# A change to a kernel

A Trainium2 kernel in raw Bass. Each change is traced through the code before it is run; then its result is given, and at the end why.

## The inputs

From the reference program:

~~~python
kernel_name = 'mk_audio_tower_d1_tok_audfeat1024_r4_4cb25a'
~~~

The reference program's inputs, by name, type and shape:

~~~text
x: float32 [32, 375, 256]
L0_tok_Wv: float32 [256, 256]
L0_tok_bv: float32 [256]
L0_tok_Wo: float32 [256, 256]
L0_tok_bo: float32 [256]
L0_tok_decay_w: float32 [32]
L0_attn_wq: float32 [256, 256]
L0_attn_bq: float32 [256]
L0_attn_wk: float32 [256, 256]
L0_attn_bk: float32 [256]
L0_attn_wv: float32 [256, 256]
L0_attn_bv: float32 [256]
L0_attn_wo: float32 [256, 256]
L0_attn_bo: float32 [256]
L0_ffn_router_w: float32 [256, 16]
L0_ffn_wg_r: float32 [16, 256, 64]
L0_ffn_wu_r: float32 [16, 256, 64]
L0_ffn_wd_r: float32 [16, 64, 256]
L0_ffn_wg_s: float32 [2, 256, 128]
L0_ffn_wu_s: float32 [2, 256, 128]
L0_ffn_wd_s: float32 [2, 128, 256]
~~~

## The kernel

This version passes the check below. Parts that the changes do not touch are left out, as marked.

~~~python
from contextlib import ExitStack
import concourse.bass as bass
from concourse import mybir
F32 = mybir.dt.float32
F32R = mybir.dt.float32r
BF16 = mybir.dt.bfloat16
I32 = mybir.dt.int32
U32 = mybir.dt.uint32
ALU = mybir.AluOpType
ACT = mybir.ActivationFunctionType
AX = mybir.AxisListType
P = 128
# ... lines 13 to 56 left out
def attention_phase(nc, sem, sh, front, experts, h2_dram, x_sorted, y_sorted, pages_cleared,
                    x, tok_Wv, tok_bv, tok_Wo, tok_bo, decay_w, wq, bq, wk, bk, wv, bv, wo, bo):
    S, D, NT, T, B = sh.S, sh.D, sh.NT, sh.T, sh.B
# ... lines 60 to 67 left out
    with ExitStack() as ctx:
        def sb(name, shape, dt=F32):
            return ctx.enter_context(nc.sbuf_tensor(name, shape, dt))
        bank = [ctx.enter_context(nc.psum_tensor(f"bank{i}", [P, BANK], F32)) for i in range(8)]
        bank_max, bank_exp = bank[0:3], bank[3:5]
        bank_pv = bank[5]
        bank_dense = bank[6:8]
        ident = sb("ident", [P, P])
        own_row = sb("own_row", [P, 2, P], BF16)
        causal = sb("causal", [P, 2, 4, P], BF16)
# ... lines 78 to 115 left out
        sums = sb("sums", [P, S])
# ... lines 117 to 145 left out
        even_kept = sem("even_kept")
# ... lines 147 to 164 left out
        row = flat1[0:1, 2304:2304 + P + BAND]
# ... lines 166 to 172 left out
        one = resid[0][0:1, 2, 0:1]
# ... lines 174 to 178 left out
        with nc.Block() as block:
# ... lines 180 to 225 left out
            def _(eng):
                eng.memset(row, 0.0).then_inc(row_set, 1)
                eng.memset(ident[:, :], 0.0).then_inc(zeroed, 1)
                eng.memset(causal[:, :, :, :], 0.0).then_inc(zeroed, 1)
                eng.memset(own_row[:, :, :], 0.0).then_inc(zeroed, 1)
# ... lines 231 to 233 left out
                for c in range(2):
                    rows = slice(64 * c, 64 * c + 64)
                    eng.wait_ge(idents, 1 + 4 * c)
                    for h in range(2):
                        eng.affine_select(out=own_row[rows, h, :], in_=own_row[rows, h, :],
                                          compare_op=ALU.not_equal, fill=1.0, base=64 * h, pattern=[[-1, P]],
                                          channel_multiplier=1).then_inc(idents, 1)
                        eng.affine_select(out=causal[rows, h, :, :], in_=causal[rows, h, :, :],
# ... lines 242 to 251 left out
            def _(eng):
# ... lines 253 to 268 left out
                for _ in range(9):
                    eng.matmul(bank[6][:, 0:BANK], own_row[:, 0, :], causal[:, 0, :, :], start=True, stop=True)
# ... lines 271 to 329 left out
        class Step:
            def __init__(self, b, i, first_dense):
# ... lines 332 to 336 left out
                self.attend = 0 <= self.real < B
                self.finish = 0 <= self.real - 1 < B
# ... lines 339 to 342 left out
            def names(b):
                mix, front, maxima, attend, finish = (0 <= b + d < B for d in (3, 2, 1, 0, -1))
                return (["hid0", "hid1"] * front + ["val0"] * maxima
                        + ["nT0", "nT1", "q0", "q1", "k0", "k1"] * front
                        + ["out0", "out1"] * finish + ["conv0", "conv1"] * mix + ["val1"] * maxima)
            def at(self, stage_shift, per, c):
                return (self.b + stage_shift) * per + c + self.i * (2 * per)
# ... lines 350 to 375 left out
        MAX_UNITS = [(0, (0, 1, 2, 3)), (1, (0, 1)), (1, (2, 3)), (2, (0,)), (2, (1,)), (2, (2,)), (2, (3,))]
        EXP_UNITS = [(2, (0, 1, 2, 3)), (1, (0, 1)), (1, (2, 3)), (0, (0,)), (0, (1,)), (0, (2,)), (0, (3,))]
        KEYS_OF = [P, 2 * P, S]
# ... lines 379 to 384 left out
        with nc.Block() as block:
            @block.tensor
            def _(eng):
# ... lines 388 to 415 left out
                                          band[0:kk, 0:n], start=(t == 0), stop=(t == NT - 1),
                                          skip_group_check=True)
                    close(last)
                def by_token(st, name, tiles, lhs, rhs):
                    ps = open_bank(st, name)
                    for n, t in enumerate(tiles):
                        tok = slice(t * P, t * P + T[t])
                        last = split_rows(ps, ps[0:T[t], n * D:(n + 1) * D],
                                          [([lhs[0][:, k, tok], lhs[1][:, k, tok]],
                                            [rhs[0][:, k, :], rhs[1][:, k, :]]) for k in range(2)], n == 0)
                    close(last)
                def hid_rows(st, n):
                    if n == 0:
                        eng.wait_ge(dense_read, st.read_before("conv1"))
                    by_token(st, f"hid{n}", [(0, 1), (2,)][n], mixed, w_mix)
                def normed_T(st, j):
                    ps = open_bank(st, f"nT{j}")
                    if j == 0:
                        eng.wait_ge(normed_done, st.at(2, NT, NT))
                    for t in range(NT):
                        last = eng.transpose(ps[:, t * P:t * P + T[t]], normed[0:T[t], t, j * P:(j + 1) * P],
                                             ident[0:T[t], 0:T[t]])
                    close(last)
                def query_key(st, name, j, w):
                    ps = open_bank(st, f"{name}{j}")
                    if name == "q" and j == 0:
                        par, k = st.product("nT1")
                        eng.wait_ge(dense_read, k + 1)
                    src = nT[st.b % 2]
                    close(split_product(ps[:, 0:S], [([w[0][:, k, j * P:(j + 1) * P], w[1][:, k, j * P:(j + 1) * P]],
                                                      [src[0][:, k, :], src[1][:, k, :]]) for k in range(2)]))
                def values(st, n):
                    by_token(st, f"val{n}", [(0, 1), (2,)][n], nT[(st.b + 1) % 2], w_v)
                def out_rows_(st, n):
                    if n == 0:
                        eng.wait_ge(attn_done, st.at(-1, 2, 2))
                    by_token(st, f"out{n}", [(0, 1), (2,)][n], attnT, w_o)
                def open_max(st, g, u):
                    n = g * UNITS + u
                    if u == 0 and g % 2 == 0:
                        eng.wait_ge(rows_loaded[(st.b + 1) % 2][g // 2], st.turn(1, 208, 208))
                    if not (st.b + 1 == 0 and isinstance(st.i, int) and n < 3):
                        eng.wait_ge(max_taken, st.at(1, GROUPS * UNITS, n + 1 - units_since_same_bank(n)))
                def scores_for_max(st, g, u, m):
                    ps = max_bank(g * UNITS + u)
                    t, heads = MAX_UNITS[u]
                    q, k = q_rows[(st.b + 1) % 2], k_rows[(st.b + 1) % 2]
                    w = KEYS_OF[t]
                    rows, slot = slice(64 * (g % 2), 64 * (g % 2) + 64), 4 * (g // 2) + heads[m]
                    last = eng.matmul(ps[0:T[t], m * w:(m + 1) * w], q[rows, slot, t * P:t * P + T[t]],
                                      k[rows, slot, 0:w], start=False, stop=(m == len(heads) - 1),
                                      skip_group_check=True)
                    if m == len(heads) - 1:
                        last.then_inc(max_scores, 1)
                def hide_later_keys(g, u):
                    ps = max_bank(g * UNITS + u)
                    t, heads = MAX_UNITS[u]
                    w, d, m = KEYS_OF[t], T[t], len(heads)
                    rows = slice(64 * (g % 2), 64 * (g % 2) + 64)
                    for h in (1, 0):
                        part, first = min(64, d - 64 * h), 64 * h
                        dst = ps[0:d, 0:m * w].rearrange("q (m w) -> q m w", w=w)[:, :, t * P + first:t * P + d]
                        group = slice(rows.start, rows.start + part)
                        eng.matmul(dst, own_row[group, h, 0:d], causal[group, h, 0:m, first:d],
                                   start=(h == 1), stop=False, skip_group_check=True)
                def open_exp(st, g, u):
                    n = g * UNITS + u
                    if u == 0 and g % 2 == 0:
                        eng.wait_ge(max_loaded[st.b % 2][g // 2], st.turn(0, 64, 64))
                    if not (st.b == 0 and isinstance(st.i, int) and n < 2):
                        eng.wait_ge(exp_done, st.at(0, GROUPS * UNITS, n - 1))
                def scores_for_exp(st, g, u, m):
                    ps = bank_exp[(g * UNITS + u) % 2]
                    t, heads = EXP_UNITS[u]
                    q, k = q_rows[st.b % 2], k_rows[st.b % 2]
                    w = CUT[t]
                    c, slot = 1 - g % 2, 4 * (g // 2) + heads[m]
                    last = eng.matmul(ps[0:T[t], m * w:(m + 1) * w],
                                      k[64 * c:64 * c + 64, slot, t * P:t * P + T[t]],
                                      q[64 * c:64 * c + 64, slot, t * P:S],
# ... lines 496 to 501 stand in the diff
                        hide_later_keys(g, u)
                    if st.attend:
# ... lines 504 to 509 stand in the diff
                def products_with_values(st, g, shift, t):
                    par = (st.b + shift) % 2
                    e = 1 - g % 2
                    if g == 0 and t == 0:
                        eng.wait_ge(dense_read, st.read_before("val1"))
                    if t == 0 and not (st.b + shift == 0 and isinstance(st.i, int) and g == 0):
                        eng.wait_ge(odd_kept if g % 2 else even_kept, st.at(shift, 2, g // 2 + g % 2))
                    if t == 0:
                        eng.wait_ge(probs_masked, st.at(shift, GROUPS * NT, g * NT + NT))
                    kk = T[t]
                    for j in range(4):
                        last = eng.matmul(bank_pv[32 * j:32 * j + 32, t * P:S],
                                          val[par][0:kk, t, 4 * (g // 2) + j, 32 * e:32 * e + 32],
                                          probs[g % 2][0:kk, j, OFF[t]:OFF[t] + CUT[t]],
                                          start=(t == 0), stop=(t == NT - 1),
                                          tile_position=(0, 32 * j), skip_group_check=True)
                    if t == NT - 1:
                        last.then_inc(pv_done, 1)
                def spin(count):
                    for _ in range(count):
                        eng.matmul(bank_pv[:, 0:BANK], own_row[:, 0, :], causal[:, 0, :, :], start=True, stop=True)
                def step(st):
                    opening = isinstance(st.i, int)
                    for n in range(GROUPS * UNITS):
                        g, u = divmod(n, UNITS)
# ... lines 535 to 541 stand in the diff
                        if u == 4:
                            for t in range(NT):
                                if g == 0 and st.finish:
                                    products_with_values(st, 3, -1, t)
                                if g > 0 and st.attend:
                                    products_with_values(st, g - 1, 0, t)
                        if n == 7 and st.maxima:
                            values(st, 0)
                        if n == 9 and st.front:
                            normed_T(st, 0)
                            normed_T(st, 1)
                        if n in (13, 15) and st.front:
                            query_key(st, "q", (13, 15).index(n), w_q)
# ... lines 555 to 560 stand in the diff
                            conv(st, (24, 27).index(n))
# ... lines 562 to 568 stand in the diff
            @block.scalar
            def _(eng):
                def take_hi(st, name, dst, rows=P, bias=None):
                    par, k = st.product(name)
                    eng.wait_ge(dense_done, k + 1)
                    src = bank_dense[par][0:rows, 0:S]
                    if bias is None:
                        ins = eng.activation(dst, src, ACT.Copy)
                    else:
                        ins = eng.activation(dst, src, ACT.Identity, bias=bias)
                    ins.then_inc(dense_hi, 1)
                def normalise(st):
                    eng.wait_ge(shift_done, st.at(2, 1, 1))
                    for t in range(NT):
                        eng.activation(normed[0:T[t], t, :], hid[st.b % 2][0:T[t], t, :], ACT.Identity,
                                       bias=shift_by[0:T[t], t:t + 1], scale=rstd[0:T[t], t:t + 1])\
                            .then_inc(normed_done, 1)
                def keep(st, g, shift):
                    half, e = g // 2, 1 - g % 2
                    if not (isinstance(st.i, int) and st.b + shift == 0 and half == 0):
                        eng.wait_ge(joined, st.at(shift, 2, half))
                    eng.wait_ge(pv_done, st.at(shift, GROUPS, g + 1))
                    eng.activation(sum_of[e][:, :], bank_pv[:, 0:S], ACT.Copy, scale=strip_half[:, 1 - e:2 - e])
                    eng.activation(attn_of[e][:, :], bank_pv[:, 0:S], ACT.Copy, scale=strip_half[:, e:e + 1])\
                        .then_inc(odd_kept if e else even_kept, 1)
                def exps(st, g, u):
                    n = g * UNITS + u
                    if u == 0 and not (isinstance(st.i, int) and st.b == 0 and g < 2):
                        eng.wait_ge(pv_done, st.at(0, GROUPS, g - 1))
                    if isinstance(st.i, int) and st.b == 0 and (g, u) == (1, 0):
                        eng.wait_ge(w_o_split, 1)
                    eng.wait_ge(exp_scores, st.at(0, GROUPS * UNITS, n + 1))
                    t, heads = EXP_UNITS[u]
                    w = CUT[t]
                    first = heads[0]
                    eng.activation(probs[g % 2][0:T[t], first:first + len(heads), OFF[t]:OFF[t] + w],
                                   bank_exp[n % 2][0:T[t], 0:len(heads) * w].rearrange("k (m w) -> k m w", w=w),
                                   ACT.Exp).then_inc(exp_done, 1)
                def clear_pages(st, rows):
                    cleared = rows.rearrange("r d -> (r d)").rearrange("(b p a c) -> b p a c", b=B, p=P, a=2)
                    eng.dma_start(cleared[st.b + 2 * st.i],
                                  zeros[:, :].rearrange("p (a c) -> p a c", a=1).broadcast_to([P, 2, FILL]))\
                        .then_inc(pages_cleared, 16)
                def first_key_rows(st, half):
                    if half == 0:
                        _, k = st.product("k1")
                        eng.wait_ge(dense_read, k + 1)
                        eng.wait_ge(rows_cleared, 2)
                    for c in range(2):
                        for n, part in enumerate((0, 1, 0)):
                            eng.dma_start(k_rows[0][ROWS[c] + 16 * n:ROWS[c] + 16 * n + 16, 4 * half:4 * half + 4, :]
                                          .bitcast(F32),
                                          k_flat[part][64 * half:64 * half + 64, c, :].bitcast(F32)
                                          ).then_inc(rows_loaded[0][half], 16)
                def step(st):
                    opens = isinstance(st.i, int) and st.b == -2
                    for n in range(GROUPS * UNITS):
                        g, u = divmod(n, UNITS)
                        if opens and n in (20, 27):
                            first_key_rows(st, (20, 27).index(n))
                        if st.attend:
                            exps(st, g, u)
                        if n == 14 and st.attend:
                            clear_pages(st, x_sorted)
                        if n == 16 and st.attend:
                            clear_pages(st, y_sorted)
                        if n == 5 and st.finish:
                            keep(st, 3, -1)
                        if n == 7 and st.front:
                            normalise(st)
                        if st.front and n in (9, 10):
                            take_hi(st, f"nT{n - 9}", nT[st.b % 2][0][:, n - 9, :])
                        if n in (11, 18) and st.attend:
                            keep(st, (11, 18).index(n), 0)
                        if st.front and n == 13:
                            if not (isinstance(st.i, int) and st.b == -2):
                                for h in range(2):
                                    eng.wait_ge(rows_loaded[(st.b + 1) % 2][h], st.turn(1, 208, 208))
                        if st.front and n in (13, 15):
                            j = (13, 15).index(n)
# ... lines 649 to 655 left out
                        if n == 25 and st.attend:
# ... lines 657 to 659 left out
            def _(eng):
# ... lines 661 to 663 left out
                def take_lo(st, name, dst, hi, rows=P, bias=None):
                    par, k = st.product(name)
                    eng.wait_ge(dense_hi, st.hi_at + [m for m in HI if m in st.dense].index(name) + 1)
                    src = bank_dense[par][0:rows, 0:S]
# ... lines 668 to 673 left out
                def maxima(st, g, u):
                    n = g * UNITS + u
                    eng.wait_ge(max_scores, st.at(1, GROUPS * UNITS, n + 1))
                    t, heads = MAX_UNITS[u]
                    hf, e = g // 2, g % 2
                    w = KEYS_OF[t]
# ... lines 680 to 735 left out
                def gather_sums(st, half, shift, piece):
# ... lines 737 to 740 left out
                    else:
                        if piece == 1:
                            eng.wait_ge(sums_ready, st.at(shift, 2, half + 1))
                        cols = slice((piece - 1) * (S // 4), piece * (S // 4))
                        eng.reciprocal(recip[:, cols], sums[:, cols]).then_inc(recip_done, 1)
                def step(st):
                    for n in range(GROUPS * UNITS):
                        g, u = divmod(n, UNITS)
                        if st.finish and n == 25:
# ... lines 750 to 754 left out
                        if st.finish and n == 21:
# ... lines 756 to 762 left out
                        if n == 4 and st.attend:
# ... lines 764 to 769 left out
                        if st.finish and n in HALF_1_AT:
# ... lines 771 to 778 left out
                        if st.attend and n in HALF_0_AT:
# ... lines 780 to 797 left out
            def _(eng):
# ... lines 799 to 816 left out
                def normalise(st, half, shift):
                    if shift == 0:
                        if st.finish:
# ... lines 820 to 831 left out
                def join(st, half, shift):
# ... lines 833 to 835 left out
                    eng.wait_ge(even_kept, st.at(shift, 2, half + 1))
# ... lines 837 to 840 left out
                def residual(st):
                    par = (st.b + 1) % 2
                    eng.wait_ge(dense_read, st.read_before("hid1"))
                    if st.finish:
# ... lines 845 to 855 left out
                def step(st):
# ... lines 857 to 860 left out
                    for g in range(GROUPS):
                        if st.attend:
                            for t in reversed(range(NT)):
                                mask(st, g, t)
                        if g == 0 and st.finish:
                            join(st, 1, -1)
                        if g == 1 and st.finish:
                            normalise(st, 1, -1)
                        if g == 1 and st.attend:
# ... lines 870 to 872 left out
                    if st.attend:
# ... lines 874 to 876 left out
            def _(eng):
# ... lines 878 to 890 left out
                def rows(st, half, name):
# ... lines 892 to 898 left out
                    if st.attend and name == "q":
# ... lines 900 to 906 left out
                    if name == "q":
                        at, slots = MAX_ROW, slice(4 * half, 4 * half + 4)
# ... lines 909 to 935 left out
                def step(st):
                    if st.attend:
# ... lines 938 to 940 left out
                    if st.front:
                        rows(st, 0, "q")
                        if not opening(st):
                            rows(st, 0, "k")
                    if st.maxima:
                        max_rows(st, 0, 1)
                    if st.finish:
# ... lines 948 to 950 left out
                    if st.front:
                        rows(st, 1, "q")
                        if not opening(st):
                            rows(st, 1, "k")
# ... lines 955 to 966 left out
    def at(self, shift, per=1, c=0):
        return (self.b + shift) * per + c + self.i * (self.unroll * per)
    def turn(self, shift, ring, per, c=0):
        return ((self.b + shift) // ring) * per + c + self.i * (self.unroll // ring * per)
def routing_phase(nc, sem, sh, experts, routed, base, h2_dram, x_sorted, route_dram, page_dram):
# ... lines 972 to 983 left out
    def group_rows(rows):
        whole = rows[0:FULL * TILES * P, :].rearrange("(g p t) f -> g p t f", p=P, t=TILES)
        rest = rows[FULL * TILES * P:, :].rearrange("(p t) f -> p t f", t=REST)
# ... lines 987 to 993 left out
    with ExitStack() as ctx:
        def sb(name, shape, dt=F32):
            return ctx.enter_context(nc.sbuf_tensor(name, shape, dt))
        bank = [ctx.enter_context(nc.psum_tensor(f"rbank{i}", [P, BANK], F32)) for i in range(8)]
# ... lines 998 to 1002 left out
        earlier = sb("earlier", [P, P], BF16)
# ... lines 1004 to 1103 left out
        with nc.Block() as block:
            @block.tensor
            def _(eng):
# ... lines 1107 to 1123 left out
                def split_product(out, w, c, st, shift):
                    n = tiles(st, shift) * P
                    rows = nT_of[(st.b + shift) % 2]
                    terms = [(i, j, k) for k in range(2) for i, j in ((0, 0), (0, 1), (1, 0))]
                    for m, (i, j, k) in enumerate(terms):
                        last = eng.matmul(out[:, 0:n], w[i][:, k, c, :], rows[j][:, k, 0:n],
# ... lines 1130 to 1247 left out
            def _(eng):
# ... lines 1249 to 1286 left out
                def result(st, half):
# ... lines 1288 to 1291 left out
                    rows = rows_of(st, -1, 2 * half, 2).rearrange("p t d -> p (t d)")
                    last = eng.tensor_tensor(rows, bank_y[half][:, 0:2 * D], rows, ALU.add)
# ... lines 1294 to 1609 left out
def pages_phase(nc, sem, sh, routed, base, x_sorted, y_sorted, route_dram, page_dram, out_rows):
# ... lines 1611 to 1616 left out
    RING = 4
# ... lines 1618 to 1622 left out
    def page_rows(rows):
        return rows.rearrange("(q a p) d -> q p a d", a=4, p=P)
    def batch_rows(rows):
        whole = rows[0:(BATCHES - 1) * 2 * P, :].rearrange("(g p h t) f -> g h p (t f)", p=P, h=2, t=2)
        rest = rows[(BATCHES - 1) * 2 * P:, :].rearrange("(p t) f -> p (t f)", t=2)
# ... lines 1628 to 1634 left out
    with ExitStack() as ctx:
        def sb(name, shape, dt=F32):
            return ctx.enter_context(nc.sbuf_tensor(name, shape, dt))
        bank = [ctx.enter_context(nc.psum_tensor(f"pbank{i}", [P, BANK], F32)) for i in range(8)]
# ... lines 1639 to 1679 left out
        with nc.Block() as block:
            @block.tensor
            def _(eng):
# ... lines 1683 to 1692 left out
                def transposes(st):
                    rows = x_rows[(st.b + 2) % RING]
                    eng.wait_ge(x_loaded[(st.b + 2) % RING], st.turn(2, RING, 16, 16))
                    for h in range(2):
                        if not st.before(2, 1):
                            eng.wait_ge(xT_done, st.at(2, 2, h - 1))
                        for n in range(2):
                            for k in range(2):
                                last = eng.transpose(bank_T[h][:, k * 2 * P + n * P:k * 2 * P + (n + 1) * P],
                                                     rows[:, 2 * h + n, k * P:(k + 1) * P], ident[:, :])
# ... lines 1703 to 1904 left out
def audio_tower(nc, x, tok_Wv, tok_bv, tok_Wo, tok_bo, decay_w, wq, bq, wk, bk, wv, bv, wo, bo,
# ... lines 1906 to 1915 left out
    with ExitStack() as ctx:
# ... lines 1917 to 1922 left out
        with ExitStack() as first_use:
            front = [[first_use.enter_context(nc.sbuf_tensor(f"{name}_{part}", [P, 2, sh.S], F32R))
# ... lines 1925 to 1952 left out
~~~

## The check

Each version is built for the chip and then run in the instruction-level simulator with its race detector on. The run must end, and the outputs must be finite and agree with the reference within bounds. A version can fail by a data race, a semaphore race, a deadlock, NaN or inf, wrong values, a read of memory that it has not written, or a refusal by the build. The simulator fills memory that was never written with NaN and refuses most reads of bytes that still belong to an earlier tile.

## Change 1, to the kernel above

~~~diff
--- before.py
+++ after.py
@@ -496,6 +496,10 @@
                                       start=(m == 0), stop=(m == len(heads) - 1), skip_group_check=True)
                     if m == len(heads) - 1:
                         last.then_inc(exp_scores, 1)
+                def spin_beside(g, width):
+                    rows = slice(64 - 64 * (g % 2), 128 - 64 * (g % 2))
+                    eng.matmul(bank_exp[g % 2][:, 0:width], own_row[rows, 0, :],
+                               causal[rows, 0, :, :].rearrange("p h k -> p (h k)")[:, 0:width], start=True, stop=True)
                 def scores(st, g, u):
                     if st.maxima:
                         open_max(st, g, u)
@@ -504,6 +508,8 @@
                         open_exp(st, g, u)
                     for m in range(4):
                         if st.maxima and m < len(MAX_UNITS[u][1]):
+                            if not st.attend:
+                                spin_beside(g, KEYS_OF[MAX_UNITS[u][0]])
                             scores_for_max(st, g, u, m)
                         if st.attend and m < len(EXP_UNITS[u][1]):
                             scores_for_exp(st, g, u, m)
@@ -535,7 +541,7 @@
                         if opening and st.b == -2 and n == 9:
                             spin(12)
                         if opening and st.b in (-1, 0) and n == 6:
-                            spin(6)
+                            spin(8)
                         scores(st, g, u)
                         if n in (1, 2) and st.front:
                             hid_rows(st, n - 1)
@@ -555,6 +561,9 @@
                         if n == 17 and st.front:
                             query_key(st, "k", 0, w_k)
                             query_key(st, "k", 1, w_k)
+                        if n == 20 and st.finish and not st.attend:
+                            eng.wait_ge(even_kept, st.at(-1, 2, 2))
+                            spin(26)
                         if n in (20, 22) and st.finish:
                             out_rows_(st, (20, 22).index(n))
                         if n in (24, 27) and st.mix:
@@ -562,7 +571,7 @@
                         if n == 27 and st.maxima:
                             values(st, 1)
                     if opening and st.b == -2:
-                        spin(38)
+                        spin(58)
                     if opening and st.b == 0:
                         eng.wait_ge(w_o_split, 1)
                 run_steps(eng, step)
~~~

### Trace

1. Hunks in order.
 - (a) New `spin_beside(g, width)`: one matmul into `bank_exp[g % 2][:, 0:width]`, reading from half the rows of `own_row` and of `causal`.
 - (b) `scores` calls it before each `scores_for_max` when `not st.attend`, with width `KEYS_OF[t]`.
 - (c) `spin(6)` becomes `spin(8)` at n == 6 of b = -1 and 0, on `bank_pv`.
 - (d) At n == 20 with `st.finish and not st.attend`: a wait on `even_kept`, then `spin(26)` on `bank_pv`.
 - (e) `spin(38)` becomes `spin(58)` at the end of b = -2.

2. When (b) runs. The call needs `st.maxima`, which by `names` is 0 <= b+1 < B, and not `attend`, which is 0 <= real < B. Only b = -1 satisfies both. There n runs 0..27, g 0..3, u 0..6. Unit 0 has four heads, so four calls; units 1 and 2 two each; units 3 to 6 one each. That is 12 calls per group and 48 in all.

3. Operand legality. For g even, `rows` is 64:128; for g odd, 0:64. The stationary operand is `own_row[rows, 0, :]`, [64, 128] bf16. The moving operand is `causal[rows, 0, :, :]`, [64, 4, 128], flattened to [64, 512] and cut to width. Both start at the same partition, 64 or 0, and both are bf16. Widths are 128, 256 and S. With `NT` of three tiles, S is at most 384, so the cut lies inside 512. The output is fp32 on 128 partitions within one 2 KiB bank. Only dim 0 carries partitions, and h k is contiguous in the free dimension. This is legal.

4. Who writes the operands? `own_row` and `causal` are cleared and filled by `memset` and `affine_select` in the first Block. The old `spin`, also in the second Block, already reads `own_row[:, 0, :]` and all of `causal[:, 0, :, :]` at b = -2, earlier on the same queue. The new reads are subsets, and no printed line of the second Block writes either tensor.

5. Does anyone read `bank_exp` during b = -1? Its printed reader is `exps`, under `if st.attend`, so first at b = 0. `scores_for_exp` first writes it at b = 0 too. At b = 0, `open_exp` skips its wait for n = 0 and 1. Could those writes meet the filler? The earlier writer is TensorE itself, and matmuls start and complete in program order, so, row tiles apart (steps 7 and 8), the real scores land after. `exps` waits `exp_scores` >= n + 1, raised by the real scores' last matmul, so it also follows every filler. Use of banks 3 and 4 by the first Block is in lines left out; the unguarded first two units at b = 0 show no tensor-side wait for them.

6. Does a leftover value or written-bit spoil the scores? The first exp matmul has `start=(m == 0)`, which clears the bits of the whole bank on its quadrants and overwrites. For m = 1..3 the columns `m * w:(m + 1) * w` find clear bits and overwrite. The filler left bits set on all four quadrants, but `exps` reads only 0:T[t], which lies in quadrants the start matmul covers. No filler value is added.

7. Row tiles are the sharper question. The Trainium skill's PSUM page says TensorE writes from different row tiles into one bank × quadrant at once collide. In b = -1, `scores_for_max` uses rows `64 * (g % 2)` while the filler uses the opposite half, so the two may overlap in the array. Their banks differ: `max_bank` is presumed among `bank_max` = bank[0:3] (its body is left out), and the filler is in bank 3 or 4. Among fillers, bank_exp[0] is always row tile 64 (g = 0, 2) and bank_exp[1] always row tile 0 (g = 1, 3). Consecutive groups change bank with the half, so two halves never share one.

8. The edge from b = -1 to b = 0. The last filler is n = 27: g = 3, row tile 0, bank_exp[1]. Then `values(st, 1)` runs at n == 27, its matmuls contracting whole tiles such as `lhs[0][:, k, tok]` over all 128 rows, which use both halves. At b = 0, n = 0 goes to bank_exp[0] with c = 1 (row 64), the same tile as that bank's last filler. n = 1 goes to bank_exp[1] with row 64, a different tile from the n = 27 filler, but `open_max` at n = 1 first waits `max_taken` at 28, which follows the n = 27 `scores_for_max`, issued after that filler. No overlap remains.

9. Accumulation in the max bank. `hide_later_keys` opens with `start=(h == 1)`, then `scores_for_max` adds with `start=False`. The filler lies between them with `start=True, stop=True`, but a start clears bits only in its own bank. The max group keeps its bits, and a group check by bank sees a separate closed group in banks 3 and 4.

10. Hunk (c). At b = -1 and b = 0, n = 6 comes before any `products_with_values`: the g = 3 call at n = 4 needs `st.finish`, false for both, and the first real one is g = 0 at n = 11 of b = 0. Its `start=(t == 0)` matmuls write each 32-partition strip over 0:S. `keep` waits `pv_done` for g + 1, raised after that. Eight or six fillers are alike. Hunk (e) precedes these and touches only the same bank.

11. Hunk (d), which step? `finish` without `attend` is real = B only. `products_with_values(st, 3, -1, t)` runs at n = 4 and raises `pv_done`. ScalarE reads bank_pv in `keep(st, 3, -1)` at n = 5: two activations, the second with e = 0, so it increments `even_kept`. `even_kept` rises for g = 1 and g = 3, two per batch. `st.at(-1, 2, 2)` is (B - 1) * 2 + 2 = 2B, the value after the last keep. ScalarE executes in strict FIFO order, and the increment sits on the later read. The 26 fillers therefore follow both reads. Would 2B - 1 already satisfy it? No; 2B is reached only with the final increment, so no other increment can meet the wait.

12. Can the wait hang? `keep(st, 3, -1)` needs `joined` at (B - 1) * 2 + 1, from the half-0 join of batch B - 1, and `pv_done` at 4B, raised by the n = 4 products. Neither depends on TensorE beyond n = 20. The next action, `out_rows_`, already waits `attn_done` at 2B, and `join` itself waits `even_kept` for the half. The new wait is thus implied by one that TensorE must meet anyway, and no cycle forms.

13. Does anything use bank_pv after those fillers? No batch follows. Other printed readers are only `keep`; normalising uses `sums` in SBUF. The routing phase allocates its banks anew in another Block. The earlier products passed `skip_group_check=True`, and `spin` does not, which is the first filler after products in that bank. The strips' products skip the check, and `bank_dense` also alternates skipped groups with unskipped transposes, so no open group is visible.

14. Weighing. The riskiest new access is the filler write to `bank_exp` beside opposite-half score matmuls. It closes through `bank_exp[g % 2]` matching the half chosen by `rows`, with `open_max`'s wait on `max_taken` at 28 before the n = 1 scores of b = 0. The bank_pv fillers at the tail are closed by the `even_kept` wait at 2B. What remains is the unseen `max_bank` and the simulator's group check. The forecast is that this version passes.

Verdict before the run: it passes the check (chance of passing: 91 in 100).

### Result

The version passed the check. It also gave the right result on a Trainium2 chip.

## Why change 1 passed

A near version failed with a data race:

~~~text
PsumBankConflict: PSUM bank conflict (core 0): PE WRITE(bank5) and the earlier PE WRITE(bank5) both use PSUM bank 5, partitions 0-31, and nothing orders them: the earlier instruction is PE instruction #217 and engine PE is only synchronized with PE instructions through #200. PSUM collision: two Tensor Engine matmuls from different row tiles (stationary operands at SBUF partitions 64 and 0, tiling mode 64x128) write the same PSUM bank quadrant (partitions 0-127 and 0-127) without ordering. The PE array runs different row tiles of one tiling mode concurrently; on trn2 this is NRT error 1004 (PSUM_COLLISION) at 4 or more fp32 columns per matmul and silently wrong sums at 1-2 columns.
[cut]
~~~

From that version to this one:

~~~diff
--- before.py
+++ after.py
@@ -499,5 +499,5 @@
                 def spin_beside(g, width):
                     rows = slice(64 - 64 * (g % 2), 128 - 64 * (g % 2))
-                    eng.matmul(bank_pv[:, 0:width], own_row[rows, 0, :],
+                    eng.matmul(bank_exp[g % 2][:, 0:width], own_row[rows, 0, :],
                                causal[rows, 0, :, :].rearrange("p h k -> p (h k)")[:, 0:width], start=True, stop=True)
                 def scores(st, g, u):
@@ -509,7 +509,7 @@
                     for m in range(4):
                         if st.maxima and m < len(MAX_UNITS[u][1]):
-                            scores_for_max(st, g, u, m)
                             if not st.attend:
                                 spin_beside(g, KEYS_OF[MAX_UNITS[u][0]])
+                            scores_for_max(st, g, u, m)
                         if st.attend and m < len(EXP_UNITS[u][1]):
                             scores_for_exp(st, g, u, m)
@@ -563,5 +563,6 @@
                             query_key(st, "k", 1, w_k)
                         if n == 20 and st.finish and not st.attend:
-                            spin(40)
+                            eng.wait_ge(even_kept, st.at(-1, 2, 2))
+                            spin(26)
                         if n in (20, 22) and st.finish:
                             out_rows_(st, (20, 22).index(n))
~~~

The place most likely to break was the filler `spin_beside`, whose row tile alternates: partitions 64:128 for even g, 0:64 for odd g. The message states the rule, and the PSUM page agrees: matmuls from different row tiles of one tiling mode may not write one bank × quadrant at once, because the array runs them concurrently.

The near version sent every filler to `bank_pv`, bank 5. Its message names two PE writes in bank 5 with stationary operands at partitions 64 and 0. The pair is likely the last filler of g = 0 (n = 6) and the first of g = 1 (n = 7). No wait between those two covers the first.

`bank_exp[g % 2]` ties the filler's bank to its half: among the fillers, bank 3 always gets row tile 64 and bank 4 always row tile 0. The opposite-half `scores_for_max` goes to another bank, likely one of `bank_max`.

At b = 0, n = 1 writes bank 4 from row 64 after the n = 27 filler from row 0, but `open_max` at n = 1 first waits `max_taken` at 28, which follows the n = 27 `scores_for_max`, issued after that filler.

The near version also issued `spin(40)` into bank 5 at the tail with no wait against the reads in `keep(st, 3, -1)`. This version waits for `even_kept` at 2B first. No message shows that second hazard: not run on its own.

The trace in hindsight. The forecast was right. Steps 7 and 8 decided it: the fillers' bank changes with their half, and `open_max`'s wait on `max_taken` at 28 separates the n = 27 filler from the n = 1 scores of b = 0. Step 11 closed the tail: `even_kept` reaches 2B only with the second read of `keep(st, 3, -1)`. Recounted: 12 fillers per group, 48 in all, and the 2B and 4B values hold. Steps 7 and 14 rested on the unseen body of `max_bank`, step 5 on left-out uses of banks 3 and 4, and step 13 on the simulator's group check. The pass settles that the simulator accepts the groups and finds no conflict in those banks; the chip run gave the right result as well.

To carry over. When filler matmuls on half the rows alternate between row tiles, check that each PSUM bank gets one row tile, or that a TensorE wait that covers the earlier matmul, or an explicit drain, stands between the two. Before a filler overwrites a bank that another engine reads, check for a wait on the last read.
